# A change to a kernel

A Trainium2 kernel in raw Bass. Each change is traced through the code before it is run; then its result is given, and at the end why.

## The inputs

The reference program's inputs, by name, type and shape:

~~~text
L0_attn_hidden: float32 [4, 1024, 256]
L0_attn_Wq: float32 [256, 256]
L0_attn_Wk: float32 [256, 256]
L0_attn_Wv: float32 [256, 256]
L0_attn_Wo: float32 [256, 256]
L0_ffn_gate_w: float32 [8, 256]
L0_ffn_lb_bias: float32 [8]
L0_ffn_expert_gate_w: float32 [8, 128, 256]
L0_ffn_expert_up_w: float32 [8, 128, 256]
L0_ffn_expert_down_w: float32 [8, 256, 128]
L0_ffn_shared_gate_w: float32 [256, 256]
L0_ffn_shared_up_w: float32 [256, 256]
L0_ffn_shared_down_w: float32 [256, 256]
~~~

## The kernel

This version passes the check below. Parts that the changes do not touch are left out, as marked.

~~~python
from contextlib import ExitStack
import concourse.bass as bass
from concourse import mybir
F32 = mybir.dt.float32
F32R = mybir.dt.float32r
I32 = mybir.dt.int32
BF16 = mybir.dt.bfloat16
ALU = mybir.AluOpType
ACT = mybir.ActivationFunctionType
AX = mybir.AxisListType
P = 128
D = 256
KT = D // P
H, HD = 16, 16
WIN = 64
GT = 256
TPG = GT // P
BPG = GT // WIN
HPT = P // HD
QH = HPT // 2
E = 8
EI = 128
MASKED = -1.0e30
EPS = 1e-5
K = 2
ZR = D + 2
def expert_tiles(T):
    return -(-((K * T + E * (P - 1)) // P) // 8) * 8
def constants(T):
    at, c = {}, 0
    for name, n in (("token", T // P), ("before", P), ("region", E), ("expert", E), ("lower", E * E),
                    ("upto", E * E), ("tile_rows", T // P), ("tile", expert_tiles(T)), ("choice", K), ("quad", HPT // 2), ("index", 1)):
        at[name] = (c, n)
        c += n
    return at, c
def layer(nc, x, wqkvo, wgate, bias, wffn, identity, consts, out):
    T = x.shape[0]
    NT = T // P
    NG = T // GT
    GPB = 1024 // GT
    XC = 8
    NS = wffn.shape[1] - E
    NTS = expert_tiles(T)
    REGION = T + P
    GA = 5
    NU = 3
    NW = E + NS
    at, NCONST = constants(T)
    with ExitStack() as ctx:
        def sb(name, shape, dt=F32):
            return ctx.enter_context(nc.sbuf_tensor(name, shape, dt))
        def sem(name):
            return ctx.enter_context(nc.semaphore(name))
        def f(ap):
            return ap.bitcast(F32)
        xs = sb("xs", [P, NT, D])
        y = sb("y", [P, TPG, D])
        yT = sb("yT", [P, 2, KT, GT], F32R)
        wA = sb("wA", [P, 2, 4, KT, D], F32R)
        wF = [sb(f"wF{a}", [P, E + NS, 6 * P], F32R) for a in range(2)]
        bd = sb("bd", [P, 2, KT, BPG, QH, WIN])
        kT = sb("kT", [P, 2, KT, BPG + 1, WIN])
        vt = sb("vt", [P, 2, TPG, H, 2 * HD])
        vm = sb("vm", [P, 2, TPG, H, 2 * HD])
        probs = sb("probs", [P, 2, KT * HPT * WIN])
        wraw = probs[:, :, :].rearrange("p a c -> p (a c)")
        shift = sb("shift", [P, 2, HPT * WIN], BF16)
        rmax = sb("rmax", [P, 2, P])
        negm = sb("negm", [32, 2, 32])
        negs = sb("negs", [2 * 32, 2, 32], BF16)
        pvs = sb("pvs", [P, 2 * KT * WIN])
        rden = sb("rden", [P, HPT])
        o = sb("o", [P, P])
        qs = sb("qs", [P, KT * GT])
        oT = sb("oT", [P, 2, 2, BPG, WIN], F32R)
        z = sb("z", [P, GPB, TPG, ZR])
        zT = sb("zT", [P, 2, KT, GT], F32R)
        graw = sb("graw", [P, KT, E])
        wG = sb("wG", [P, 2, KT, 2, E], F32R)
        stats = sb("stats", [P, 2, TPG, 6])
        mv = sb("mv", [P, 2, TPG, 2])
        rstd = sb("rstd", [P, 2, TPG])
        mhalf, epsb = sb("mhalf", [P, TPG]), sb("epsb", [P, TPG])
        identf = sb("identf", [P, P])
        identb = sb("identb", [P, P], BF16)
        window_mask = sb("window_mask", [P, P], BF16)
        mask_first = sb("mask_first", [P, P], BF16)
        onesf = sb("onesf", [P, P])
        logits = sb("logits", [P, NT, E])
        biasb = sb("biasb", [P, E])
        wraw_of = sb("wraw_of", [P, 2, 6 * P])
        cst = sb("cst", [P, NCONST])
        before = sb("before", [P, P], BF16)
        onesb = sb("onesb", [P, P], BF16)
        cmp_gt, cmp_eq = sb("cmp_gt", [P, TPG, E, E]), sb("cmp_eq", [P, TPG, E, E])
        maskf = cmp_gt[:, :, :, :].rearrange("p t e f -> p (t e f)")
        rank = sb("rank", [P, TPG, E])
        chosen = sb("chosen", [P, 2, K, TPG, E])
        sel = sb("sel", [P, NT, E], BF16)
        seen = sb("seen", [P, E], BF16)
        picked = sb("picked", [P, K + 1, TPG, E])
        slots = sb("slots", [P, TPG, E])
        slot = sb("slot", [P, GPB, K, TPG], I32)
        fill = sb("fill", [P, ZR])
        fill_at = sb("fill_at", [P, E], I32)
        counts = sb("counts", [P, 4, E])
        tile_e, tile_w = sb("tile_e", [P, NTS]), sb("tile_w", [P, NTS])
        tile_ei, tile_row = sb("tile_ei", [P, NTS + 2], I32), sb("tile_row", [P, NTS], I32)
        dest = sb("dest", [P, 8], I32)
        wD = sb("wD", [P, NS, 2 * P])
        wAflat = wA[:, :, :, :, :].rearrange("p a w k c -> p (a w k c)")
        z1 = wAflat[:, 0:2 * 2 * D].rearrange("p (b a c) -> p b a c", b=2, a=2)
        hT = wAflat[:, 2048:2048 + 2 * 2 * P].rearrange("p (b a c) -> p b a c", b=2, a=2)
        ps = ctx.enter_context(nc.psum_tensor("ps", [P, 8, 512], F32))
        S = [ps[:, 2 * i:2 * i + 2, :] for i in range(2)]
        yo = vm[:, :, :, :, :].rearrange("p a t h d -> p (a t h d)").rearrange("p (b c) -> p b c", b=8)
        vtflat = vt[:, :, :, :, :].rearrange("p a t h d -> p (a t h d)")
        hf = vtflat[:, 0:NU * GT].rearrange("p (a c) -> p a c", a=NU)
        sg = vtflat[:, NU * GT:2 * NU * GT].rearrange("p (a c) -> p a c", a=NU)
        h1 = vtflat[:, 1536:1536 + 4 * P].rearrange("p (a b c) -> p a b c", a=2, b=2)
        ya = [flat[:, c:c + K * TPG * D].rearrange("p (t j d) -> p j t d", j=K, t=TPG) for flat, n in (
            (bd[:, :, :, :, :, :].rearrange("p a m n h q -> p (a m n h q)"), 4),
            (z[:, :, :, :].rearrange("p g t c -> p (g t c)"), 2), (wraw, 2))
            for c in range(0, n * K * TPG * D, K * TPG * D)]
        NY = len(ya)
        zin = z[:, :, :, :].rearrange("p g t c -> p (g t) c")
        fit, fit_tiles = probs[:, 0, 0:E], probs[:, 0, E:2 * E]
        e_col, start_col, off_col, row_col, w_col = (probs[:, 0, 16 + i:17 + i] for i in range(5))
        diag = [probs[:, 0, 64 + NTS * i:64 + NTS * (i + 1)] for i in range(3)]
        esc = probs[:, 0, 640:640 + NT * E].rearrange("p (t e) -> p t e", e=E)
        token_sum = probs[:, 0, 896:896 + NT]
        wsum = probs[:, 1, 640:640 + E]
        few = probs[:, 1, 704:704 + E * NT].rearrange("p (e k) -> p e k", e=E)
        def const(name):
            return cst[:, at[name][0]:at[name][0] + at[name][1]]
        s_zt = [sem(f"zT_loaded_{i}") for i in range(5)]
        zt_places = [flat.rearrange("p (a k c) -> p a k c", a=2, k=KT) for flat in (
            wAflat[:, 2560:3584], yT[:, :, :, :].rearrange("p a k c -> p (a k c)"), wAflat[:, 1024:2048],
            oT[:, :, :, :, :].rearrange("p a k b c -> p (a k b c)"), zT[:, :, :, :].rearrange("p a k c -> p (a k c)"))]
        zt_order = [g % 2 for g in range(GA)] + [(g - GA) % 5 for g in range(GA, NG)]
        zt_of = [(zt_places[n], s_zt[n], 16 * (zt_order[:g].count(n) + 1)) for g, n in enumerate(zt_order)]
        PV, RT, BANK_A, BANK_B = 4, 5, 6, 7
        unit_banks = (0, 1, BANK_A)
        pv = ps[:, PV, 0:2 * KT * WIN].rearrange("p (r q) -> p r q", r=2 * KT)
        pvT = ps[:, PV, 2 * KT * WIN:2 * KT * WIN + KT * P].rearrange("p (h d) -> p h d", h=HPT)
        o_T = ps[:, PV, 0:P]
        LAST = BPG * NG - 1
        pvs_of_last = qs[:, 0:2 * KT * WIN]
        wo_banks = (BANK_A, 2)
        def pv_bank(b):
            return 1 if isinstance(b, int) and b == LAST else PV
        s_x = [sem(f"x_loaded_{i}") for i in range(XC)]
        s_x0 = sem("first_x_loaded")
        s_w2 = sem("weights_vo_loaded")
        s_masks, s_bd2 = sem("masks_ready"), sem("first_q_by_other_heads")
        s_w = sem("weights_loaded")
        s_id, s_const = sem("identity_loaded"), sem("constants_loaded")
        s_wf = [sem(f"ffn_weights_loaded_{i}") for i in range(2)]
        s_pool = sem("pool_setup")
        s_setup = sem("constants_ready")
        s_v1 = sem("first_keys_zeroed")
        s_pad = sem("padding_zeroed")
        s_wA = sem("attention_weights_split")
        s_wAl = sem("attention_weights_lo")
        s_bn = [sem(f"bn_stats_{i}_ready") for i in range(2)]
        s_st = [sem(f"mean_var_{i}_ready") for i in range(2)]
        s_ve = [sem(f"var_eps_{i}_ready") for i in range(2)]
        s_rs = [sem(f"rstd_{i}_ready") for i in range(2)]
        s_yz = [sem("y_ready"), sem("z_ready")]
        s_yTp, s_yTh, s_yTl = sem("yT_in_psum"), sem("yT_hi"), sem("yT_lo")
        s_qp, s_qs, s_bd = sem("q_in_psum"), sem("q_copied"), sem("q_by_heads")
        s_kp, s_k = sem("k_in_psum"), sem("k_copied")
        s_vp, s_v = sem("v_in_psum"), sem("v_copied")
        s_halo = sem("key_halo_copied")
        s_S, s_R, s_RT = sem("scores_in_psum"), sem("block_maxima"), sem("maxima_transposed")
        s_nm, s_nh, s_nl = sem("neg_max"), sem("neg_max_hi"), sem("neg_max_lo")
        s_mr = [sem("mrow_loaded_0"), sem("mrow_loaded_1")]
        s_M, s_P = sem("scores_shifted"), sem("probs_ready")
        s_pv, s_pvc, s_pvT = sem("pv_in_psum"), sem("pv_copied"), sem("pv_by_queries")
        s_rc, s_o, s_oTp = sem("reciprocals"), sem("o_ready"), sem("oT_in_psum")
        s_oTh, s_oTl = sem("oT_hi"), sem("oT_lo")
        s_wo, s_x2 = sem("attention_out_in_psum"), sem("x2_ready")
        s_zTp, s_zTh, s_zTl = sem("zT_in_psum"), sem("zT_hi"), sem("zT_lo")
        s_lgp, s_lg = sem("logits_in_psum"), sem("logits_ready")
        s_zst = sem("zT_stored")
        s_tok = sem("tokens_numbered")
        s_pl = sem("places_step")
        s_rk, s_cum, s_sl, s_ix, s_sc = (sem("ranking_step"), sem("places_in_psum"), sem("places_copied"),
                                         sem("slots_ready"), [sem(f"rows_scattered_{i}") for i in range(GPB)])
        s_dg, s_tb, s_dw, s_wb = (sem("table_columns"), sem("table_in_psum"), sem("weight_column"), sem("tile_weights_in_psum"))
        s_wD = sem("shared_down_weights_loaded")
        s_cnt, s_fo, s_fill, s_tab, s_tw = (sem("counts_in_psum"), sem("fill_places"), sem("tiles_filled"),
                                            sem("tile_table"), sem("tile_weights"))
        s_zin, s_ysc = [sem(f"rows_loaded_{i}") for i in range(8)], [sem(f"rows_out_{i}") for i in range(8)]
        s_T, s_zh, s_zl = sem("rows_transposed"), sem("rows_hi"), sem("rows_lo")
        s_g1, s_s1, s_h1 = sem("tile_gate_up"), sem("tile_silu"), sem("tile_hidden")
        s_hT, s_hTh, s_hTl = sem("hidden_transposed"), sem("hiddenT_hi"), sem("hiddenT_lo")
        s_d1, s_y1, s_ds = sem("tile_out"), sem("tile_scaled"), sem("tile_places")
        s_ya = [sem(f"expert_rows_{i}") for i in range(NY)]
        s_yy, s_cb = sem("expert_rows_together"), sem("expert_rows_added")
        s_wG = sem("router_weights_split")
        s_esc = sem("router_scores")
        s_rt, s_cs, s_tot = sem("routing_step"), sem("column_sums"), sem("totals_in_psum")
        s_wFh, s_wFl = sem("expert_weights_hi"), sem("expert_weights_lo")
        s_gu, s_sg = sem("gate_up_in_psum"), sem("silu_ready")
        s_hf = sem("hidden_ready")
        s_yd, s_acc, s_out = sem("ffn_out_in_psum"), sem("rows_accumulated"), sem("out_stored")
        z_slots = nc.dram_tensor("z_slots", (E * REGION + P, ZR), F32, kind="Internal").ap()
        y_rows = nc.dram_tensor("y_rows", (K * T, D), F32, kind="Internal").ap()
        zT_dram = nc.dram_tensor("zT_scratch", (NG, P, 2 * KT * GT), F32, kind="Internal").ap()
        def wait_apart(eng, s, value):
            if not isinstance(value, int):
                value = eng.to_reg(value)
                eng.wait_ge(s_w, 16)
            eng.wait_ge(s, value)
        def after(eng, s, value):
            if not isinstance(value, int) or value > 0:
                eng.wait_ge(s, value)
        def weights_at(w):
            return (w + E) % NW
        def sweep(eng, step, prologue, epilogue):
            prologue()
            for g in range(NG):
                step(g, g // GPB, g % GPB, g % 2, min(g, 3), min(NG - 1 - g, 2))
            epilogue()
        def sweep_tiles(eng, tile, begin=None):
            def eight(q, first, last):
                if begin:
                    begin(q)
                for m in range(8):
                    tile(q, m, first, last)
            for q in range(NTS // 8):
                eight(q, q == 0, q == NTS // 8 - 1)
        def later(q, m, d):
            return 8 * q + m + d, q + (m + d) // 8, (m + d) % 8
        XPC = NT // XC
        with nc.Block() as block:
            @block.sync
            def _(eng):
                xv = x.rearrange("(t p) d -> p t d", p=P)
                eng.dma_start(xs[:, 0:TPG, :], xv[:, 0:TPG, :]).then_inc(s_x0, 16)
                eng.dma_start(wraw[:, 0:1024], wqkvo[:, 0:1024]).then_inc(s_w, 16)
                eng.dma_start(identf[:, :], identity).then_inc(s_id, 16)
                eng.dma_start(xs[:, TPG:XPC, :], xv[:, TPG:XPC, :]).then_inc(s_x[0], 16)
                eng.dma_start(cst[:, :], consts).then_inc(s_const, 16)
                eng.dma_start(wraw[:, 1024:2048], wqkvo[:, 1024:2048]).then_inc(s_w2, 16)
                eng.dma_start(graw[:, :, :], wgate).then_inc(s_const, 16)
                eng.dma_start(biasb[:, :], bias.partition_broadcast(P)).then_inc(s_const, 16)
                def load_x(i):
                    eng.dma_start(xs[:, i * XPC:(i + 1) * XPC, :],
                                  xv[:, i * XPC:(i + 1) * XPC, :]).then_inc(s_x[i], 16)
                load_x(1)
                eng.wait_ge(s_w2, 16)
                for i in range(2, XC):
                    load_x(i)
                def load_weights(w):
                    after(eng, s_wFl, 2 * (w - 1))
                    eng.dma_start(wraw_of[:, w % 2, :], wffn[:, weights_at(w), :]).then_inc(s_wf[w % 2], 16)
                load_weights(0)
                load_weights(1)
                eng.dma_start(wD[:, :, :], wffn[:, E:E + NS, 4 * P:6 * P]).then_inc(s_wD, 16)
                def load_mrow(b, pb):
                    for part, ready in enumerate((s_nh, s_nl)):
                        eng.wait_ge(ready, b + 1)
                        eng.dma_start(shift[32 * part:P:64, pb, :].rearrange("m (a c) -> m a c", c=32),
                                      negs[32 * part:32 * part + 32, pb, :]).then_inc(s_mr[pb], 16)
                def store_zt(G):
                    eng.wait_ge(s_zTl, G + 1)
                    eng.wait_ge(s_zTh, G + 1)
                    dst = zT_dram[G] if isinstance(G, int) else zT_dram[bass.ds(G, 1), :, :].rearrange("o p c -> p (o c)")
                    eng.dma_start(dst, f(zT[:, :, :, :]).rearrange("p a k c -> p (a k c)")).then_inc(s_zst, 16)
                def step(g, turn, place, par, old, ahead):
                    for n in range(BPG):
                        if ahead or n < BPG - 1:
                            load_mrow(BPG * g + n + 1, (n + 1) % 2)
                        if n == 1 and 4 <= g < NW + 2:
                            load_weights(g - 2)
                        if n == 1 and old >= 2:
                            store_zt(g - 2)
                def prologue():
                    eng.wait_ge(s_pad, 1)
                    load_mrow(0, 0)
                def epilogue():
                    eng.wait_ge(s_S, BPG * NG)
                    eng.wait_ge(s_zst, 32)
                    for g in range(2):
                        eng.dma_start(f(zt_of[g][0]), zT_dram[g].rearrange("p (a k c) -> p a k c", a=2, k=KT)
                                      ).then_inc(zt_of[g][1], 16)
                    store_zt(NG - 2)
                    store_zt(NG - 1)
                    eng.wait_ge(s_zst, 16 * NG)
                sweep(eng, step, prologue, epilogue)
                eng.wait_ge(s_setup, 1)
                eng.wait_ge(s_fo, 1)
                fill_regs = [eng.alloc_register(f"fill_{e}") for e in range(E)]
                eng.load(fill_regs, fill_at[0:1, :])
                for e in range(E):
                    row = eng.snap(fill_regs[e], min_val=0, max_val=E * REGION - P)
                    eng.dma_start(z_slots[bass.ds(row, P), :], fill[:, :]).then_inc(s_fill, 16)
                eng.dma_start(z_slots[E * REGION:E * REGION + P, :], fill[:, :]).then_inc(s_fill, 16)
                eng.wait_ge(s_fill, 16 * (E + 1))
                for c in range(GPB):
                    eng.wait_ge(s_sc[c], 64 * NG // GPB)
                eng.wait_ge(s_tab, 1)
                row_regs = [eng.alloc_register(f"row_{m}") for m in range(8)]
                def rows_of(q):
                    eng.load(row_regs, tile_row[0:1, bass.ds(8 * q, 8)])
                def load_rows(q8, m8, first, last):
                    t, q, m = later(q8, m8, 0)
                    row = eng.snap(row_regs[m8], min_val=0, max_val=E * REGION)
                    after(eng, s_T, t - 7)
                    after(eng, s_ds, t - 7)
                    eng.dma_start(zin[:, m, :], z_slots[bass.ds(row, P), :]).then_inc(s_zin[m], 16)
                sweep_tiles(eng, load_rows, rows_of)
                yv = y_rows.rearrange("(t p j) d -> p t (j d)", p=P, j=K)
                ov = out.rearrange("(t p) d -> p t d", p=P)
                def load_experts_rows(g):
                    eng.dma_start(ya[g % NY].rearrange("p j t d -> p t j d").rearrange("p t j d -> p t (j d)"),
                                  yv[:, TPG * g:TPG * (g + 1), :]).then_inc(s_ya[g % NY], 16)
                for m in range(8):
                    eng.wait_ge(s_ysc[m], 16 * (NTS // 8))
                for g in range(NY):
                    load_experts_rows(g)
                for g in range(NG):
                    eng.wait_ge(s_cb, g + 1)
                    if g + NY < NG:
                        load_experts_rows(g + NY)
                    eng.dma_start(ov[:, TPG * g:TPG * (g + 1), :], xs[:, TPG * g:TPG * (g + 1), :]).then_inc(s_out, 16)
                eng.wait_ge(s_out, 16 * NG)
            @block.gpsimd
            def _(eng):
                count = [0]
                def chain(ins):
                    count[0] += 1
                    ins.then_inc(s_pool, 1)
                    eng.wait_ge(s_pool, count[0])
                chain(eng.memset(mhalf[:, :], -0.5))
                chain(eng.memset(epsb[:, :], EPS))
                def rstd_of(which, value):
                    eng.wait_ge(s_st[which], TPG * value)
                    eng.tensor_tensor(rstd[:, which, :], mv[:, which, :, 1], epsb[:, :], ALU.add).then_inc(s_ve[which], 1)
                    eng.wait_ge(s_ve[which], value)
                    eng.tensor_tensor(rstd[:, which, :], rstd[:, which, :], mhalf[:, :], ALU.pow).then_inc(s_rs[which], 1)
                eng.memset(shift[:, :, :], 0.0).then_inc(s_pad, 1)
                eng.memset(rmax[:, :, :], 0.0).then_inc(s_pad, 1)
                chain(eng.memset(maskf[:, :], 0.0))
                for lo in (0, 64):
                    for c, q, base in ((0, 1, -1), (64, -1, 0)):
                        sl = maskf[lo:lo + 64, c:c + 64]
                        chain(eng.affine_select(out=sl, in_=sl, compare_op=ALU.is_ge, fill=MASKED, base=base,
                                                pattern=[[q, WIN]], channel_multiplier=-q))
                chain(eng.tensor_copy(window_mask[:, :], maskf[:, :]))
                chain(eng.memset(maskf[:, 0:64], MASKED))
                chain(eng.tensor_copy(mask_first[:, :], maskf[:, :]))
                rstd_of(0, 1)
                eng.wait_ge(s_id, 16)
                eng.tensor_copy(identb[:, :], identf[:, :]).then_inc(s_masks, 1)
                eng.memset(onesb[:, :], 1.0).then_inc(s_masks, 1)
                chain(eng.memset(onesf[:, :], 1.0))
                rstd_of(0, 2)
                eng.wait_ge(s_const, 48)
                chain(eng.tensor_copy(before[:, :], const("before")))
                chain(eng.memset(fill[:, 0:D], 0.0))
                chain(eng.memset(fill[:, D:D + 1], 1.0 * K * T))
                chain(eng.memset(fill[:, D + 1:D + 2], -1.0))
                eng.memset(seen[:, :], 0.0).then_inc(s_setup, 1)
                eng.wait_ge(s_setup, 1)
                def places(G, c):
                    eng.wait_ge(s_rk, 8 * (G + 1))
                    eng.tensor_tensor(picked[:, K, :, :], chosen[:, G % 2, 0, :, :],
                                      const("expert").unsqueeze(1).to_broadcast([P, TPG, E]), ALU.mult).then_inc(s_pl, 1)
                    eng.wait_ge(s_sl, G + 1)
                    eng.tensor_tensor(picked[:, 0:K, :, :], slots[:, :, :].unsqueeze(1).to_broadcast([P, K, TPG, E]),
                                      chosen[:, G % 2, :, :, :], ALU.mult).then_inc(s_pl, 1)
                    eng.tensor_tensor(seen[:, :], seen[:, :], sel[:, TPG * G, :], ALU.add).then_inc(s_pl, 1)
                    eng.wait_ge(s_pl, 8 * G + 3)
                    eng.tensor_tensor(seen[:, :], seen[:, :], sel[:, TPG * G + 1, :], ALU.add).then_inc(s_pl, 1)
                    for n, w in ((5, 4), (6, 2), (7, 1)):
                        eng.tensor_tensor(picked[:, :, :, 0:w], picked[:, :, :, 0:w], picked[:, :, :, w:2 * w],
                                          ALU.add).then_inc(s_pl, 1)
                        eng.wait_ge(s_pl, 8 * G + n)
                    eng.tensor_copy(slot[:, c, :, :], picked[:, 0:K, :, 0]).then_inc(s_ix, 1)
                    eng.tensor_copy(z[:, c, :, D + 1], picked[:, K, :, 0]).then_inc(s_pl, 1)
                def scatter(G, c, pairs=range(TPG * K)):
                    if 0 in pairs:
                        eng.wait_ge(s_pl, 8 * (G + 1))
                        eng.wait_ge(s_ix, G + 1)
                    for n in pairs:
                        t, j = n // K, n % K
                        eng.indirect_dma_start(z_slots, bass.IndirectOffsetOnAxis(ap=slot[:, c, j, t:t + 1], axis=0),
                                               z[:, c, t, :], None, bounds_check=E * REGION - 1,
                                               oob_is_err=False).then_inc(s_sc[c], 16)
                def step(g, turn, place, par, old, ahead):
                    if g and g + 2 < NG:
                        rstd_of(0, g + 3)
                    if g >= GPB:
                        places(g - GPB, place)
                        scatter(g - GPB, place, (0, 1))
                    if not ahead:
                        scatter(g - GPB, place, (2, 3))
                        places(g - 3, (place + 1) % GPB)
                        scatter(g - 3, (place + 1) % GPB, (0, 1))
                    if old:
                        if g > GPB:
                            eng.wait_ge(s_sc[(g - 1) % GPB], 64 * ((g - 1) // GPB))
                        rstd_of(1, g)
                    if g >= GPB and ahead:
                        scatter(g - GPB, place, (2, 3))
                def prologue():
                    rstd_of(0, 3)
                def epilogue():
                    scatter(NG - 4, 0, (2, 3))
                    places(NG - 3, 1)
                    eng.wait_ge(s_sc[(NG - 1) % GPB], 64 * ((NG - 1) // GPB))
                    rstd_of(1, NG)
                    scatter(NG - 3, 1)
                    places(NG - 2, 2)
                    scatter(NG - 2, 2)
                    places(NG - 1, 3)
                    scatter(NG - 1, 3)
                sweep(eng, step, prologue, epilogue)
                def rows_out(q8, m8, first, last):
                    t, q, m = later(q8, m8, 0)
                    wait_apart(eng, s_y1, t + 1)
                    wait_apart(eng, s_ds, t + 1)
                    eng.indirect_dma_start(y_rows, bass.IndirectOffsetOnAxis(ap=dest[:, m:m + 1], axis=0),
                                           yo[:, m, :], None, bounds_check=K * T - 1, oob_is_err=False
                                           ).then_inc(s_ysc[m], 16)
                sweep_tiles(eng, rows_out)
                for g in range(NG):
                    rows = ya[g % NY]
                    eng.wait_ge(s_ya[g % NY], 16 * (g // NY + 1))
                    eng.tensor_tensor(rows[:, 0, :, :], rows[:, 0, :, :], rows[:, 1, :, :], ALU.add).then_inc(s_yy, 1)
            @block.tensor
            def _(eng):
                def product(out, lhsT, rhs, start, stop, skip=False):
                    for n, (a, b) in enumerate(((0, 0), (0, 1), (1, 0))):
                        mm = eng.matmul(out, lhsT(a), rhs(b), start=start and n == 0,
                                        stop=stop and n == 2, skip_group_check=skip)
                    return mm
                def bank(n):
                    return ps[:, n, :].rearrange("p (a c) -> p a c", a=2)
                def transposes(src, out_bank, s_done):
                    for k in range(KT):
                        for t in range(TPG):
                            mm = eng.transpose(bank(out_bank)[:, k, t * P:(t + 1) * P],
                                               src[:, t, k * P:(k + 1) * P], identf[:, :])
                    mm.then_inc(s_done, 1)
                def yT_of(G):
                    eng.wait_ge(s_yz[0], TPG * (G + 1))
                    transposes(y, BANK_A, s_yTp)
                def q_of(G, chunks=range(KT), ks=range(KT)):
                    if 0 in chunks and 0 in ks:
                        eng.wait_ge(s_yTl, G + 1)
                    for m in chunks:
                        for k in ks:
                            mm = product(bank(BANK_A)[:, m, :], lambda a: wA[:, a, 0, k, m * P:(m + 1) * P],
                                         lambda b: yT[:, b, k, :], k == 0, k == KT - 1)
                    if KT - 1 in chunks:
                        mm.then_inc(s_qp, 1)
                def k_of(G, chunks=range(KT), ks=range(KT), to=BANK_A):
                    if 0 in chunks and 0 in ks and to == BANK_A:
                        eng.wait_ge(s_qs, G + 1)
                    for m in chunks:
                        for k in ks:
                            mm = product(bank(to)[:, m, :], lambda a: wA[:, a, 1, k, m * P:(m + 1) * P],
                                         lambda b: yT[:, b, k, :],
                                         k == 0, k == KT - 1)
                    if KT - 1 in chunks:
                        mm.then_inc(s_kp, 1)
                def v_of(G, tiles=range(TPG), ks=range(KT), read=s_k):
                    if 0 in tiles and 0 in ks:
                        eng.wait_ge(read, G + 1)
                    for t in tiles:
                        for k in ks:
                            mm = product(bank(BANK_A)[:, t, :], lambda a: yT[:, a, k, t * P:(t + 1) * P],
                                         lambda b: wA[:, b, 2, k, :], k == 0, k == KT - 1)
                    if TPG - 1 in tiles:
                        mm.then_inc(s_vp, 1)
                def scores_of(b, par, n, mask):
                    rows = [slice(64 * c, 64 * c + 64) for c in range(2)]
                    for c in range(2):
                        eng.matmul(S[n % 2][:, c, :].rearrange("p (h q) -> p h q", q=WIN), mask[rows[c], :],
                                   identb[rows[c], 64 * c:64 * c + 64].unsqueeze(1).to_broadcast([64, HPT, WIN]),
                                   start=True, stop=False)
                    for m in range(KT):
                        for c in range(2):
                            mm = eng.matmul(S[n % 2][:, c, m * QH * WIN:(m + 1) * QH * WIN],
                                            kT[rows[c], par, m, n:n + 2, :].rearrange("p a c -> p (a c)"),
                                            bd[rows[c], par, m, n, :, :].rearrange("p h q -> p (h q)"),
                                            start=False, stop=m == KT - 1)
                    mm.then_inc(s_S, 1)
                def maxima_T(b, n):
                    eng.wait_ge(s_R, b + 1)
                    if n is not None:
                        eng.wait_ge(s_nm, b)
                    eng.transpose(ps[:, RT, 0:P], rmax[:, (n or 0) % 2, :], identf[:, :]).then_inc(s_RT, 1)
                def shift_of(b, g, n):
                    eng.wait_ge(s_mr[n % 2], 32 * (2 * g + n // 2 + 1))
                    for c in range(2):
                        mm = eng.matmul(S[n % 2][:, c, :], onesb[64 * c:64 * c + 64, :], shift[64 * c:64 * c + 64, n % 2, :],
                                        start=False, stop=True, skip_group_check=True)
                    mm.then_inc(s_M, 1)
                def pv_of(b, par, n, wait):
                    eng.wait_ge(s_P, b + 1)
                    into = ps[:, pv_bank(b), 0:2 * KT * WIN].rearrange("p (r q) -> p r q", r=2 * KT)
                    if wait:
                        eng.wait_ge(s_oTl, b)
                    v = (vm, vt)[n % 2]
                    for r in range(2 * KT):
                        for i in range(4):
                            h = HPT * (r % 2) + 4 * (r // 2) + i
                            mm = eng.matmul(into[32 * i:32 * i + 32, r, :], v[:, par, n // 2, h, :],
                                            probs[:, n % 2, h * WIN:(h + 1) * WIN], start=True, stop=True)
                    mm.then_inc(s_pv, 1)
                def pvT_of(b):
                    eng.wait_ge(s_pvc, b + 1)
                    src = pvs_of_last if pv_bank(b) != PV else pvs
                    for c in range(KT):
                        mm = eng.transpose(ps[:, pv_bank(b), (KT + c) * P:(KT + c + 1) * P], src[:, c * P:(c + 1) * P],
                                           identf[:, :])
                    mm.then_inc(s_pvT, 1)
                def oT_of(b):
                    eng.wait_ge(s_o, b + 1)
                    eng.transpose(ps[:, pv_bank(b), 0:P], o[:, :], identf[:, :]).then_inc(s_oTp, 1)
                def wo_of(G, tiles=range(TPG)):
                    if 0 in tiles:
                        eng.wait_ge(s_oTl, BPG * (G + 1))
                        after(eng, s_zTl, G)
                    for t in tiles:
                        for c in range(2):
                            mm = product(bank(BANK_B)[:, t, :], lambda a: oT[:, a, c, 2 * t:2 * t + 2, :].rearrange("p b q -> p (b q)"),
                                         lambda b: wA[:, b, 3, c, :], c == 0, c == 1)
                        mm.then_inc(s_wo, 1)
                def wo_of_last(t):
                    eng.wait_ge(s_oTl, BPG * NG - 2 + 2 * t)
                    for c in range(2):
                        mm = product(bank(wo_banks[t])[:, t, :], lambda a: oT[:, a, c, 2 * t:2 * t + 2, :].rearrange("p b q -> p (b q)"),
                                     lambda b: wA[:, b, 3, c, :], c == 0, c == 1)
                    mm.then_inc(s_wo, 1)
                def zT_of(G, c):
                    eng.wait_ge(s_x2, TPG * (G + 1))
                    eng.wait_ge(s_yz[1], TPG * (G + 1))
                    if isinstance(G, int) and G == NG - 1:
                        transposes(z[:, c], PV, s_zTp)
                    else:
                        after(eng, s_lg, G)
                        transposes(z[:, c], BANK_B, s_zTp)
                def logits_of(G, tiles=range(TPG)):
                    if 0 in tiles:
                        eng.wait_ge(s_zTl, G + 1)
                    for t in tiles:
                        for k in range(KT):
                            for a in range(2):
                                mm = eng.matmul(ps[:, BANK_B, 16 * t:16 * t + 16], zT[:, a, k, t * P:(t + 1) * P],
                                                wG[:, a, k, :, :].rearrange("p a e -> p (a e)"),
                                                start=(k == 0 and a == 0), stop=(k == KT - 1 and a == 1))
                    if TPG - 1 in tiles:
                        mm.then_inc(s_lgp, 1)
                def places_of(G):
                    eng.wait_ge(s_rk, 8 * (G + 1))
                    after(eng, s_ix, G)
                    one = [sel[:, bass.ds(TPG * G + t, 1), :].rearrange("p o e -> p (o e)") for t in range(TPG)]
                    out = [ps[:, RT, 256 + E * t:256 + E * (t + 1)] for t in range(TPG)]
                    eng.matmul(out[0], before[:, :], one[0], start=True, stop=False)
                    eng.matmul(out[0], onesb[:, :], seen[:, :], start=False, stop=True)
# ... lines 567 to 653 left out
                def down(i):
                    g, e = i // NS, i % NS
                    eng.wait_ge(s_hf, i + 1)
                    if e == 0:
                        after(eng, s_acc, g - 1)
                    for t in range(TPG):
                        mm = eng.matmul(bank(2 + (g + GA) % 2)[:, t, :], hf[:, i % NU, t * P:(t + 1) * P], wD[:, e, :],
                                        start=e == 0 and t == 0, stop=e == NS - 1, skip_group_check=True)
                    mm.then_inc(s_yd, 1)
# ... lines 663 to 717 left out
                def experts_of(q):
                    eng.load(expert_regs[8 * (q % 2):8 * (q % 2) + 8], tile_ei[0:1, bass.ds(8 * q, 8)])
                def weights(e, a, c0, c1):
                    return wF[a][:, bass.ds(e, 1), c0:c1].rearrange("p o c -> p (o c)")
                def rows_T(t, q, m):
                    eng.wait_ge(s_zin[m], 16 * (q + 1))
                    after(eng, s_zl, t - 1)
                    for k in range(KT):
                        mm = eng.transpose(ps[:, 4 + m % 2, k * P:(k + 1) * P], zin[:, m, k * P:(k + 1) * P], identf[:, :])
                    mm.then_inc(s_T, 1)
                def tile_gate_up(t, q, m):
                    e = eng.snap(expert_regs[t % 16], min_val=0, max_val=E - 1)
                    eng.wait_ge(s_zl, t + 1)
                    after(eng, s_h1, t - 1)
                    for k in range(KT):
                        mm = product(ps[:, m % 2, 0:2 * P], lambda a: z1[:, m % 2, a, k * P:(k + 1) * P],
                                     lambda b: weights(e, b, 2 * k * P, 2 * (k + 1) * P), k == 0, k == KT - 1)
                    mm.then_inc(s_g1, 1)
                def hidden_T(t, q, m):
                    eng.wait_ge(s_h1, t + 1)
                    if isinstance(t, int) and t == 1:
                        eng.wait_ge(s_tw, 1)
                    after(eng, s_hTl, t - 1)
                    eng.transpose(ps[:, 6 + m % 2, 0:P], h1[:, m % 2, 1, :], identf[:, :]).then_inc(s_hT, 1)
                def tile_down(t, q, m):
                    e = eng.snap(expert_regs[t % 16], min_val=0, max_val=E - 1)
                    eng.wait_ge(s_hTl, t + 1)
                    if t < 2:
                        eng.wait_ge(s_acc, GA - 1 + t)
                    after(eng, s_y1, t - 1)
                    product(ps[:, 2 + m % 2, 0:D], lambda a: hT[:, m % 2, a, :],
                            lambda b: weights(e, b, 4 * P, 6 * P), True, True).then_inc(s_d1, 1)
# ... lines 750 to 775 left out
                def flat(ap):
                    return ap.rearrange("p a k c -> p (a k c)")
                def hi_of(dst, src_bank, s_in, s_out, G):
                    eng.wait_ge(s_in, G + 1)
                    eng.copy(dst, ps[:, src_bank, :].rearrange("p (a c) -> p a c", a=2)).then_inc(s_out, 1)
# ... lines 781 to 791 left out
                def q_copy(G):
                    eng.wait_ge(s_qp, G + 1)
                    eng.copy(qs[:, :], ps[:, BANK_A, :]).then_inc(s_qs, 1)
                    eng.wait_ge(s_qs, G + 1)
                def q_by_heads(G, par, heads, last=QH - 1):
                    for h in heads:
                        spread = eng.activation(bd[:, par, :, :, h, :],
                                                qs[:, :].rearrange("p (m n q) -> p m n q", m=KT, n=BPG),
                                                ACT.Copy, scale=const("quad")[:, h:h + 1])
                        if h == last:
                            spread.then_inc(s_bd, 1)
                def k_copy(G, par, at=BANK_A):
                    eng.wait_ge(s_kp, G + 1)
                    eng.copy(kT[:, par, :, 1:BPG + 1, :].rearrange("p k b c -> p k (b c)"),
                             ps[:, at, :].rearrange("p (a c) -> p a c", a=2)).then_inc(s_k, 1)
                def exp_of(b, n, first):
                    eng.wait_ge(s_M, b + 1)
                    if not (first and n < 2):
                        eng.wait_ge(s_pv, b - 1)
                    eng.activation(probs[:, n % 2, :], S[n % 2].rearrange("p a c -> p (a c)"), ACT.Exp,
                                   scale=HD ** -0.5).then_inc(s_P, 1)
                def pv_copy(b):
                    eng.wait_ge(s_pv, b + 1)
                    dst = pvs_of_last if pv_bank(b) != PV else pvs[:, :]
                    eng.copy(dst, ps[:, pv_bank(b), 0:2 * KT * WIN]).then_inc(s_pvc, 1)
                def oT_hi(b, n):
                    eng.wait_ge(s_oTp, b + 1)
                    eng.copy(oT[:, 0, :, n, :], ps[:, pv_bank(b), 0:P].rearrange("p (c q) -> p c q", c=2)).then_inc(s_oTh, 1)
                def zT_hi(G, stored):
                    if stored:
                        eng.wait_ge(s_zst, 16 * G)
                    if isinstance(G, int) and G == NG - 1:
                        eng.wait_ge(s_lgp, NG - 1)
                        hi_of(zT[:, 0, :, :], PV, s_zTp, s_zTh, G)
                    else:
                        hi_of(zT[:, 0, :, :], BANK_B, s_zTp, s_zTh, G)
# ... lines 828 to 863 left out
                    def weights_hi(w):
                        eng.copy(wA[:, 0, w, :, :].rearrange("p k c -> p (k c)"),
                                 wraw[:, w * 512:(w + 1) * 512]).then_inc(s_wA, 1)
# ... lines 867 to 879 left out
                def load_zt(i):
                    g = i // NS
                    for n in [n for n in range(g + 1, NG) if zt_order[n] == zt_order[g]][:1]:
                        eng.dma_start(f(zt_of[n][0]), zT_dram[n].rearrange("p (a k c) -> p a k c", a=2, k=KT)
                                      ).then_inc(zt_of[n][1], 16)
                def silu_of(i):
                    eng.wait_ge(s_gu, i + 1)
                    after(eng, s_hf, i - 2)
                    eng.activation(sg[:, i % NU, :], ps[:, unit_banks[i % NU], 0:GT], ACT.Silu).then_inc(s_sg, 1)
                    if i % NS == NS - 1:
                        load_zt(i)
# ... lines 891 to 907 left out
                def rows_hi(t, q, m):
                    eng.wait_ge(s_T, t + 1)
                    after(eng, s_g1, t - 1)
                    eng.copy(z1[:, m % 2, 0, :], ps[:, 4 + m % 2, 0:D]).then_inc(s_zh, 1)
# ... lines 912 to 919 left out
                def silu(t, q, m):
                    eng.wait_ge(s_g1, t + 1)
                    after(eng, s_h1, t - 1)
                    eng.activation(h1[:, m % 2, 0, :], ps[:, m % 2, 0:P], ACT.Silu).then_inc(s_s1, 1)
                def hidden_hi(t, q, m):
                    eng.wait_ge(s_hT, t + 1)
                    after(eng, s_d1, t - 1)
                    eng.copy(hT[:, m % 2, 0, :], ps[:, 6 + m % 2, 0:P]).then_inc(s_hTh, 1)
                def scaled(t, q, m):
                    eng.wait_ge(s_d1, t + 1)
                    after(eng, s_ysc[m], 16 * q)
                    w = tile_w[:, t:t + 1] if isinstance(t, int) else tile_w[:, bass.ds(t, 1)]
                    eng.activation(yo[:, m, :], ps[:, 2 + m % 2, 0:D], ACT.Copy, scale=w).then_inc(s_y1, 1)
                def tile(q, m, first, last):
                    if not (last and m >= 6):
                        rows_hi(*later(q, m, 2))
                    if not (last and m == 7):
                        silu(*later(q, m, 1))
                    hidden_hi(*later(q, m, 0))
                    if not (first and m == 0):
                        scaled(*later(q, m, -1))
# ... lines 941 to 948 left out
                def lo_of(dst, hi, src_bank, s_in, s_out, G):
                    eng.wait_ge(s_in, G + 1)
                    eng.tensor_tensor(dst, ps[:, src_bank, :].rearrange("p (a c) -> p a c", a=2), f(hi),
                                      ALU.subtract).then_inc(s_out, 1)
                def statistics(which, G, first=range(TPG), last=True):
                    for t in first:
                        eng.bn_stats(stats[:, which, t, :], xs[:, bass.ds(TPG * G + t, 1), :].rearrange("p o d -> p (o d)")
                                     ).then_inc(s_bn[which], 1)
                    for t in range(TPG) if last else ():
                        wait_apart(eng, s_bn[which], TPG * G + t + 1)
                        eng.bn_aggr(mv[:, which, t, :], stats[:, which, t, :]).then_inc(s_st[which], 1)
                def normalise(which, G, c=0):
                    eng.wait_ge(s_rs[which], G + 1)
                    for t in range(TPG):
                        eng.tensor_scalar((y, z[:, c])[which][:, t, 0:D],
                                          xs[:, bass.ds(TPG * G + t, 1), :].rearrange("p o d -> p (o d)"),
                                          mv[:, which, t, 0:1], rstd[:, which, t:t + 1], ALU.subtract, ALU.mult
                                          ).then_inc(s_yz[which], 1)
                    if which == 1:
                        eng.tensor_copy(z[:, c, :, D], cst[:, bass.ds(TPG * G, TPG)]).then_inc(s_tok, 1)
                def maxima(b, n):
                    eng.wait_ge(s_S, b + 1)
                    eng.tensor_reduce(rmax[:, n % 2, 0:32], S[n % 2].rearrange("p a (c q) -> p (a c) q", q=32), AX.X,
                                      ALU.max, apply_transpose=True).then_inc(s_R, 1)
                def neg_max(b, n):
                    eng.wait_ge(s_RT, b + 1)
                    eng.tensor_reduce(negm[:, n % 2, :], ps[0:32, RT, 0:P].rearrange("p (g q) -> p q g", g=4), AX.X,
                                      ALU.max, negate=True).then_inc(s_nm, 1)
                    eng.wait_ge(s_nm, b + 1)
                    eng.tensor_copy(negs[0:32, n % 2, :], negm[:, n % 2, :]).then_inc(s_nh, 1)
                    eng.wait_ge(s_nh, b + 1)
                    eng.tensor_tensor(negs[32:64, n % 2, :], negm[:, n % 2, :], negs[0:32, n % 2, :],
                                      ALU.subtract).then_inc(s_nl, 1)
                def o_of(b):
                    eng.wait_ge(s_pvT, b + 1)
                    by_rows = ps[:, pv_bank(b), 2 * KT * WIN:2 * KT * WIN + KT * P].rearrange("p (h d) -> p h d", h=HPT)
                    if b == LAST:
                        eng.wait_ge(s_oTp, LAST)
                    eng.reciprocal(rden[:, :], by_rows[:, :, HD]).then_inc(s_rc, 1)
                    eng.wait_ge(s_rc, b + 1)
                    eng.tensor_tensor(o[:, :].rearrange("p (h d) -> p h d", h=HPT), by_rows[:, :, 0:HD],
                                      rden[:, :].unsqueeze(2).to_broadcast([P, HPT, HD]), ALU.mult).then_inc(s_o, 1)
                def oT_lo(b, n):
                    eng.wait_ge(s_oTh, b + 1)
                    eng.tensor_tensor(oT[:, 1, :, n, :], ps[:, pv_bank(b), 0:P].rearrange("p (c q) -> p c q", c=2), f(oT[:, 0, :, n, :]),
                                      ALU.subtract).then_inc(s_oTl, 1)
                def residual(G):
                    eng.wait_ge(s_wo, TPG * (G + 1))
                    for t in range(TPG):
                        xt = xs[:, TPG * G + t, :]
                        eng.tensor_tensor(xt, xt, ps[:, BANK_B, t * D:(t + 1) * D], ALU.add).then_inc(s_x2, 1)
                    eng.wait_ge(s_x2, TPG * (G + 1))
                def residual_of_last(t):
                    eng.wait_ge(s_wo, TPG * (NG - 1) + t + 1)
                    xt = xs[:, NT - TPG + t, :]
                    eng.tensor_tensor(xt, xt, ps[:, wo_banks[t], t * D:(t + 1) * D], ALU.add).then_inc(s_x2, 1)
                    eng.wait_ge(s_x2, TPG * (NG - 1) + t + 1)
                def split_weights(w, half):
                    eng.wait_ge(s_wFh, w + 1)
                    c = slice(3 * P * half, 3 * P * (half + 1))
                    eng.tensor_tensor(wF[1][:, weights_at(w), c], wraw_of[:, w % 2, c], f(wF[0][:, weights_at(w), c]),
                                      ALU.subtract).then_inc(s_wFl, 1)
                def logits_add(G):
                    eng.wait_ge(s_lgp, G + 1)
                    eng.tensor_reduce(logits[:, bass.ds(TPG * G, TPG), :],
                                      ps[:, BANK_B, 0:32].rearrange("p (t a e) -> p t e a", t=2, a=2), AX.X,
                                      ALU.add).then_inc(s_lg, 1)
                def link(ins, value):
                    ins.then_inc(s_rk, 1)
                    eng.wait_ge(s_rk, value)
# ... lines 1019 to 1037 left out
                def places_copy(G):
                    eng.wait_ge(s_cum, G + 1)
                    after(eng, s_ix, G)
                    eng.tensor_tensor(slots[:, :, :], ps[:, RT, 256:256 + TPG * E].rearrange("p (t e) -> p t e", e=E),
                                      const("region").unsqueeze(1).to_broadcast([P, TPG, E]), ALU.add).then_inc(s_sl, 1)
# ... lines 1043 to 1106 left out
                    def weights_lo(w):
                        eng.wait_ge(s_wA, w + 1)
                        eng.tensor_tensor(wA[:, 1, w, :, :].rearrange("p k c -> p (k c)"), wraw[:, w * 512:(w + 1) * 512],
                                          f(wA[:, 0, w, :, :]).rearrange("p k c -> p (k c)"), ALU.subtract).then_inc(s_wAl, 1)
# ... lines 1111 to 1134 left out
                def hidden_of(i):
                    eng.wait_ge(s_sg, i + 1)
                    after(eng, s_yd, i - 2)
                    u = i % NU
                    eng.tensor_tensor(hf[:, u, :], sg[:, u, :], ps[:, unit_banks[u], GT:2 * GT], ALU.mult).then_inc(s_hf, 1)
                def accumulate(g):
                    eng.wait_ge(s_yd, NS * (g + 1))
                    xg = xs[:, TPG * g:TPG * (g + 1), :].rearrange("p t d -> p (t d)")
                    eng.tensor_tensor(xg, xg, ps[:, 2 + (g + GA) % 2, :], ALU.add).then_inc(s_acc, 1)
                count = [0]
                def chain(ins):
                    count[0] += 1
                    ins.then_inc(s_rt, 1)
                    eng.wait_ge(s_rt, count[0])
# ... lines 1149 to 1169 left out
                def tile_places():
                    chain(eng.memset(tile_ei[:, :], 0))
                    eng.wait_ge(s_tb, 1)
                    chain(eng.tensor_scalar(tile_row[:, :], ps[:, BANK_B, 64 + NTS:64 + 2 * NTS], 1.0 * E * REGION, None, ALU.min))
                    chain(eng.tensor_scalar(tile_ei[:, 0:NTS], ps[:, BANK_B, 64:64 + NTS], 1.0 * (E - 1), None, ALU.min))
                    chain(eng.tensor_copy(tile_e[:, :], ps[:, BANK_B, 64:64 + NTS]))
                    eng.memset(h1[:, 0, 0, 0:1], 0.0).then_inc(s_tab, 1)
                def token_weights():
                    eng.wait_ge(s_esc, 1)
                    chain(eng.tensor_tensor(esc, esc, sel[:, :, :], ALU.mult))
                    chain(eng.tensor_reduce(token_sum, esc, AX.X, ALU.add))
                def weight_sums():
                    chain(eng.tensor_scalar(token_sum, token_sum, 1e-8, None, ALU.add))
                    chain(eng.reciprocal(token_sum, token_sum))
                    chain(eng.tensor_tensor(esc, esc, token_sum.unsqueeze(2).to_broadcast([P, NT, E]), ALU.mult))
                    eng.tensor_reduce(wsum, esc.rearrange("p t e -> p e t"), AX.X, ALU.add).then_inc(s_cs, 1)
                def mean_weights():
                    eng.wait_ge(s_tot, 1)
                    chain(eng.tensor_scalar(mean_w, tokens, 1.0, None, ALU.max))
                    chain(eng.reciprocal(mean_w, mean_w))
                    chain(eng.tensor_tensor(mean_w, mean_w, ps[:, BANK_B, 0:E], ALU.mult))
                def weight_column():
                    chain(eng.tensor_scalar(fit, const("expert"), e_col, None, ALU.is_equal))
                    chain(eng.tensor_tensor(fit, fit, mean_w, ALU.mult))
                    chain(eng.tensor_reduce(w_col, fit, AX.X, ALU.add))
                    eng.tensor_scalar(diag[2], identf[:, 0:NTS], w_col, None, ALU.mult).then_inc(s_dw, 1)
                def tile_weights():
                    eng.wait_ge(s_wb, 1)
                    eng.tensor_copy(tile_w[:, :], ps[:, BANK_B, 256:256 + NTS]).then_inc(s_tw, 1)
                def epilogue():
                    def zT_lo(G):
                        lo_of(zT[:, 1, :, :], zT[:, 0, :, :], PV if G == NG - 1 else BANK_B, s_zTh, s_zTl, G)
# ... lines 1202 to 1245 left out
                def rows_lo(t, q, m):
                    eng.wait_ge(s_zh, t + 1)
                    eng.tensor_tensor(z1[:, m % 2, 1, :], ps[:, 4 + m % 2, 0:D], f(z1[:, m % 2, 0, :]),
                                      ALU.subtract).then_inc(s_zl, 1)
                def hidden(t, q, m):
                    eng.wait_ge(s_s1, t + 1)
                    after(eng, s_hT, t - 1)
                    eng.tensor_tensor(h1[:, m % 2, 1, :], h1[:, m % 2, 0, :], ps[:, m % 2, P:2 * P], ALU.mult).then_inc(s_h1, 1)
                def hidden_lo(t, q, m):
                    eng.wait_ge(s_hTh, t + 1)
                    eng.tensor_tensor(hT[:, m % 2, 1, :], ps[:, 6 + m % 2, 0:P], f(hT[:, m % 2, 0, :]),
                                      ALU.subtract).then_inc(s_hTl, 1)
                def destinations(t, q, m):
                    eng.wait_ge(s_zin[m], 16 * (q + 1))
                    after(eng, s_ysc[m], 16 * q)
                    eng.tensor_scalar(dest[:, m:m + 1], zin[:, m, D + 1:D + 2], tile_e[:, t:t + 1], zin[:, m, D:D + 1],
                                      ALU.not_equal, ALU.add).then_inc(s_ds, 1)
                def tile(q, m, first, last):
                    if not (last and m >= 6):
                        rows_lo(*later(q, m, 2))
                    if not (last and m == 7):
                        hidden(*later(q, m, 1))
                    hidden_lo(*later(q, m, 0))
                    destinations(*later(q, m, 0))
# ... lines 1270 to 1274 left out
                def combined(g):
                    eng.wait_ge(s_yy, g + 1)
                    eng.wait_ge(s_acc, max(g, GA - 1) + 1)
                    eng.tensor_tensor(xs[:, TPG * g:TPG * (g + 1), :], xs[:, TPG * g:TPG * (g + 1), :],
                                      ya[g % NY][:, 0, :, :], ALU.add).then_inc(s_cb, 1)
# ... lines 1280 to 1291 left out
def kernel(**inputs):
# ... lines 1293 to 1296 left out
    def transposed(w):
        return w.T.reshape(KT, P, w.shape[0]).transpose(1, 0, 2)
# ... lines 1299 to 1304 left out
    def expert(gate, up, down):
        return np.concatenate([np.stack([transposed(gate), transposed(up)], 2).reshape(P, -1), down.T], 1)
# ... lines 1307 to 1311 left out
    T = x.shape[0] * x.shape[1]
# ... lines 1313 to 1341 left out
    args = [nc.dram_tensor(k, v.shape, my.dt.from_np(v.dtype), kind="ExternalInput").ap() for k, v in arrays.items()]
    args.append(nc.dram_tensor("out", arrays["x"].shape, my.dt.float32, kind="ExternalOutput").ap())
# ... lines 1344 to 1347 left out
~~~

## The check

Each version is built for the chip and then run in the instruction-level simulator with its race detector on. The run must end, and the outputs must be finite and agree with the reference within bounds. A version can fail by a data race, a semaphore race, a deadlock, NaN or inf, wrong values, a read of memory that it has not written, or a refusal by the build. The simulator fills memory that was never written with NaN and refuses most reads of bytes that still belong to an earlier tile.

## Change 1, to the kernel above

~~~diff
--- before.py
+++ after.py
@@ -23,7 +23,7 @@
 MASKED = -1.0e30
 EPS = 1e-5
 K = 2
-ZR = D + 2
+ZR = D + 16
 def expert_tiles(T):
     return -(-((K * T + E * (P - 1)) // P) // 8) * 8
 def constants(T):
~~~

### Trace

1. The diff has one hunk: `ZR` goes from D+2 = 258 to D+16 = 272. It resizes `z` [P, GPB, TPG, ZR], its view `zin` [P, 8, ZR], two of the `ya` views, `fill` [P, ZR] and the DRAM tensor `z_slots` (E*REGION+P, ZR). No semaphore, PSUM bank or loop changes.

2. Space. `load_weights(g - 2)` for `4 <= g < NW + 2` needs NG of at least 11, and `esc` (640 to 896) allows NT up to 32. With NG a multiple of GPB = 4, NG is 12 or 16; the larger gives T = 4096, NT = 32, NTS = 72. `z` grows from 8256 to 8704 bytes and `fill` from 1032 to 1088, so 504 bytes together. The printed allocations at NT = 32 come to about 190,772 bytes plus 7168 per shared expert. NS is set in left-out lines of `kernel`; with NS = 2 the total is 205,108, under the roughly 208 KiB (212,992 bytes) that the Trainium skill's "SBUF — State Buffer" gives as usable. NS = 3 would give 212,276, still below that figure, with a few hundred bytes to spare. No overflow is shown.

3. Do the aliases still fit? `z` flattens to 4*2*272 = 2176 elements, and `ya` takes two ranges of K*TPG*D = 1024, ending at 2048. `zin` merges g and t, whose strides are 544 and 272, so the merge is exact. Row 7 begins at element 1904 and ends at 2176. The views stay in bounds.

4. Do source and destination widths agree? The scatter takes `z[:, c, t, :]`, 272 elements, to a 272-wide row of `z_slots`. The fill takes `fill[:, :]`, 272 wide, to 128 rows. The load takes 272-wide rows into `zin[:, m, :]`. Indices count rows, and `bounds_check=E * REGION - 1` does not depend on ZR. The element size is unchanged, so alignment holds. Shapes close.

5. Who writes the new columns of `fill`? The gpsimd setup has `eng.memset(fill[:, 0:D], 0.0)`, then `fill[:, D:D + 1]`, then `fill[:, D + 1:D + 2]`: columns 0 to 255, 256 and 257. Columns 258 to 271 get nothing. The sync queue later runs `eng.dma_start(z_slots[bass.ds(row, P), :], fill[:, :])` for e = 0 to 7 and once more at row E*REGION. Each of the nine copies reads 14 unwritten floats per partition. Before the change, the three memsets covered all 258 columns.

6. Who writes the new columns of `z`? `normalise(1, G, c)` writes `[:, t, 0:D]`, then `eng.tensor_copy(z[:, c, :, D], ...)`; `places` writes `z[:, c, :, D + 1]`. Columns 258 to 271 again have no printed writer. At g = GPB = 4, gpsimd runs `places(0, 0)` and `scatter(0, 0, (0, 1))`, whose source is `z[:, 0, 0, :]`, all 272 columns. That is the first trip, and it precedes the fill copies, which come after the whole sweep. A middle trip, G = 5 into place 1, reads the same kind of gap, and the last, G = NG-1 into place 3, does too. The named buffer `z` has its own allocation and `ya` over it is written only after the scatters, so no other name supplies those bytes earlier.

7. Could a left-out line write them? Parts of `prologue`, `step` and `epilogue` are not printed, so a hidden write to `z` cannot be excluded by its text. The gpsimd block with the memsets of `fill` is printed whole, and its named slices stop at D+2.

8. Would the gap reach a result? `rows_T` reads `zin[:, m, k * P:(k + 1) * P]` for k = 0, 1, ending at column 255; `destinations` reads D and D+1. After the load, the padding columns are read by no printed compute instruction. The values of the outputs would therefore be right; the failure lies in the DMA's source read, not the arithmetic.

9. Ordering: the waits on `s_sc`, `s_fill`, `s_zin` and `s_T` count instructions, not bytes. For example `64 * NG // GPB` is four scatters of 16 per group, NG/4 groups per place. The wider footprint stays inside the same guarded rows, so no new race or deadlock follows.

10. Forecast: the certain fault is the DMA read of 14 never-written floats per row, met first at the scatter for group 0 and again at the `fill` copies. It is expected to be refused as an uninitialised read; a simulator that only notices NaN in transit would name it E, and one that lets DMA carry NaN silently would let it pass.

Verdict before the run: it reads memory that it has not written, or goes out of bounds (chance of passing: 10 in 100).

### Result

The version read memory that it had not written, or went out of bounds.

~~~text
RuntimeError: Attempt to read data for sbuf tensor z (id: 26) accessed memory that's partially uninitialized
~~~

## Trying a fix

Step 6 found it: the message's `z` is the source of the scatter, whose columns 258 to 271 no printed line writes. While the scatter reads all 272 columns, a repair must write them before the first scatter. Step 5's same gap in `fill` needs mending too; both belong in the gpsimd setup, before every DMA read.

~~~diff
--- before.py
+++ after.py
@@ -363,5 +363,6 @@
                 chain(eng.memset(fill[:, 0:D], 0.0))
                 chain(eng.memset(fill[:, D:D + 1], 1.0 * K * T))
-                chain(eng.memset(fill[:, D + 1:D + 2], -1.0))
+                chain(eng.memset(fill[:, D + 1:ZR], -1.0))
+                chain(eng.memset(zin[:, :, D + 2:ZR], 0.0))
                 eng.memset(seen[:, :], 0.0).then_inc(s_setup, 1)
                 eng.wait_ge(s_setup, 1)
~~~

All 272 columns of `fill` and `z` then have a writer, and each row loaded into `zin` is whole. The new memset completes through `chain` before `s_setup` and before `rstd_of(1, 1)`, so scatters and `normalise` follow it. `s_pool` gains one increment after all the older ones, harmless to a hidden wait. No space is added. A left-out line that uses `z` early, or depends on `ZR`, is the remaining risk. Chance of passing: 89 in 100.

The patched version passed the check.

The run confirms that, with both memsets in place, nothing unwritten is read and the outputs agree; the patched version was not run on a chip. The patch removes the unwritten reads themselves and gives up no part of the change; by the printed lines, no output depends on the values that it puts into the padding. Neither memset was tested alone. In the opening of this section, "no printed line writes" is false: `load_rows` writes all 272 columns through `zin`, though only after the scatters.

## Why change 1 failed

That the scatter's read of unwritten bytes is refused comes from the message and the check. Before the change, `ZR = D + 2` made the writers of `z`, `normalise` with `0:D` and column `D` and `places` with column `D + 1`, cover the whole row.

On a chip the 14 columns would carry arbitrary bits to `z_slots` and back. The printed consumers use columns 0 to 255, `D` and `D + 1`, so by the code only the checker objects; a chip run is not run.

The trace in hindsight. The forecast was right. Step 6 decided it: it set the three column writes of `z` against the width of the scatter source and placed the first read at g = 4, ahead of the `fill` copies. Recounted: 448 + 56 = 504 bytes of growth, and the totals for NS = 2 and NS = 3 hold. Two details are false. Step 1 says that the change resizes two of the `ya` views, but each keeps its K*TPG*D = 1024 elements, as step 3 counts; only the buffer `z` under them grows. Step 6 says that the new columns have no printed writer, but `load_rows` writes them through `zin`, too late for the scatters. The forecast rests on neither. Step 2 left NS open, and step 7 could not exclude a left-out writer of `z`. The message settles the second: the bytes were partly unwritten. The gap of step 5 in `fill` is, by the printed lines, a second one of the same kind, which the failing run did not reach; the patched version fills it by widening the memset from column `D + 1` to `ZR`.

To carry over. When a constant widens a row that is written by column slices but read whole, as by a DMA, list the columns written before that read and compare them with the new width, for every buffer that uses the constant.
